# A change to a kernel

A Trainium2 kernel in raw Bass. Each change is traced through the code before it is run; then its result is given, and at the end why.

## The inputs

From the reference program:

~~~python
kernel_name = 'mk_vit_tower_d1_tok_img768_r4_52b52c'
~~~

The reference program's inputs, by name, type and shape:

~~~text
x: float32 [16, 96, 96, 3]
L0_tok_W_proj: float32 [768, 192]
L0_tok_b_proj: float32 [192]
L0_tok_pos_table: float32 [36, 192]
L0_attn_Wq: float32 [192, 384]
L0_attn_Wk: float32 [192, 384]
L0_attn_Wv: float32 [192, 192]
L0_attn_lambda_p: float32 [12, 1, 1]
L0_attn_Wo: float32 [192, 192]
L0_attn_bo: float32 [192]
L0_ffn_router_w: float32 [8, 192]
L0_ffn_probe_w: float32 [24, 192]
L0_ffn_router_emb: float32 [8, 24]
L0_ffn_fatigue: float32 [8]
L0_ffn_energy: float32 [8]
L0_ffn_w_fast1: float32 [8, 192, 768]
L0_ffn_w_slow1: float32 [8, 192, 768]
L0_ffn_h_fast1: float32 [8, 192, 768]
L0_ffn_m_gate1: float32 [8]
L0_ffn_b1: float32 [8, 768]
L0_ffn_w_fast2: float32 [8, 768, 192]
L0_ffn_w_slow2: float32 [8, 768, 192]
L0_ffn_h_fast2: float32 [8, 768, 192]
L0_ffn_m_gate2: float32 [8]
L0_ffn_b2: float32 [8, 192]
~~~

## The kernel

This version passes the check below. Parts that the changes do not touch are left out, as marked.

~~~python
from contextlib import ExitStack
import numpy as np
import concourse.bass as bass
from concourse import mybir
F32 = mybir.dt.float32
F32R = mybir.dt.float32r
F16 = mybir.dt.float16
I32 = mybir.dt.int32
U32 = mybir.dt.uint32
ALU = mybir.AluOpType
ACT = mybir.ActivationFunctionType
AX = mybir.AxisListType.X
IMAGES, SIDE, CH, PATCH = 16, 96, 3, 16
GRID = SIDE // PATCH
KEYS = GRID * GRID
TOK = IMAGES * KEYS
C = 192
KP = C // 2
PK = PATCH * PATCH * CH // 128
GROUPS = 2
GI = IMAGES // GROUPS
GT = TOK // GROUPS
TT = 96
NT = TOK // TT
TG = NT // GROUPS
HEADS, D = 12, 16
TRI = 3
ROWS = TRI * KEYS
NTRI = HEADS // TRI
QC = 4
E, HID = 8, 768
HC = HID // 128
CAP = 256
ST = CAP // 128
ROUNDS = -(-TOK // CAP)
XROW = C + 4
DR = 24
EPS = 1e-5
XS_PARTS = ((0, 1), (1, 2), (2, 4), (4, 8))
STAGES = 3
TOTALS_AT = ({1: 4, 2: 5, 4: 6, 5: 7}, {2: 4, 3: 5, 5: 6, 6: 7})
BEYOND = 4096.0
FALLBACK_LINKS = 12
SBANK = (4, 0)
QKBANK = ((2, 3, 0, 1), (0, 1, 2, 3))
W1N, W2N = 2 * HID, HC * C
_cols = {}
_next = 0
for _name, _n in (("ident", 128), ("before", TT), ("qmask", TRI), ("lam", NTRI),
                  ("energy", E), ("fatigue", E), ("iota", E), ("token", NT),
                  ("slot", E * ST), ("expert", E * ST), ("bo", C), ("bp", C), ("rw", 2 * E),
                  ("probeT", 2 * DR), ("probe", C), ("embT", E)):
    _cols[_name] = (_next, _next + _n)
    _next += _n
SMALL = _next
def build(nc, patches, pos, wqk, wvo, small, w1, w2, wsmall, b2, out):
    ctx = ExitStack()
    with ctx:
        def sb(name, shape, dt=F32):
            return ctx.enter_context(nc.sbuf_tensor(name, shape, dt))
        def sem(name):
            return ctx.enter_context(nc.semaphore(name))
        psum = ctx.enter_context(nc.psum_tensor("psum", [128, 8, 512], F32))
        bank = [psum[:, i, :] for i in range(8)]
        v_dram = nc.dram_tensor("v_rows", [2, TOK, C], F32, kind="Internal").ap()
        xs_dram = nc.dram_tensor("slot_rows", [E * CAP, XROW], F32, kind="Internal").ap()
        stage = sb("stage", [128, STAGES, 2 * W1N + 2 * W2N])
        wsm = sb("wsm", [128, E, HC + 2])
        ready = sb("ready", [128, 2, 2 * W1N + 2 * W2N], F32R)
        w1h = [ready[0:KP, s, 0:W1N].rearrange("p (k n) -> p k n", k=2) for s in range(2)]
        w1l = [ready[0:KP, s, W1N:2 * W1N].rearrange("p (k n) -> p k n", k=2) for s in range(2)]
        w2h = [ready[:, s, 2 * W1N:2 * W1N + W2N].rearrange("p (k n) -> p k n", k=HC) for s in range(2)]
        w2l = [ready[:, s, 2 * W1N + W2N:].rearrange("p (k n) -> p k n", k=HC) for s in range(2)]
        PW = TOK + C
        later = stage[:, 1:, :].rearrange("p s n -> p (s n)")
        pwraw = later[:, 0:PK * PW].rearrange("p (k n) -> p k n", k=PK)
        pwh = ready[:, 0, 0:PK * PW].rearrange("p (k n) -> p k n", k=PK)
        pwl = ready[:, 1, 0:PK * PW].rearrange("p (k n) -> p k n", k=PK)
        QKN = 2 * 2 * QC * 128
        VON = 2 * 2 * C
# ... lines 81 to 86 left out
        def small_of(name, rows=128):
            a, b = _cols[name]
            return sm[0:rows, a:b]
        ones = sb("ones", [128, 128])
        ones16 = sb("ones16", [TT, 128], F16)
        before16 = sb("before16", [TT, TT], F16)
# ... lines 93 to 103 left out
        QBN, KTN = 2 * QC * GI * 128, 2 * QC * GT
        q0 = sb("q0", [128, QBN], F16)
        k0 = sb("k0", [128, KTN], F16)
        qk1 = stage[:, 2, :].bitcast(F16)
        qb = [a.rearrange("p (s c b n) -> p s c b n", s=2, c=QC, b=GI) for a in (q0[:, :], qk1[:, 0:QBN])]
        kT = [a.rearrange("p (s c n) -> p s c n", s=2, c=QC) for a in (k0[:, :], qk1[:, QBN:QBN + KTN])]
        vrow = sb("vrow", [TT, TG, 2, C])
        vb = sb("vb", [128, GROUPS * GI * 2 * 2 * TRI * D])
        vbd = vb[0:2 * KEYS, :].rearrange("p (g b a j n) -> p g b a j n", g=GROUPS, b=GI, a=2, j=TRI)
        ex = sb("ex", [ROWS, 3, 2 * NTRI, KEYS])
        dif = sb("dif", [ROWS, 4, NTRI, KEYS])
# ... lines 115 to 166 left out
        small_in, pos_in, qk_in, vo_in, wsmall_in = (
            sem("small_in"), sem("pos_in"), sem("qk_in"), sem("vo_in"), sem("wsmall_in"))
        slow_in = [[sem(f"slow{p}_in{s}") for s in range(STAGES)] for p in (1, 2)]
        fast_in = [[sem(f"fast{p}_in{s}") for s in range(STAGES)] for p in (1, 2)]
        zero_there = sem("zero_there")
        zero_out, v_out, v_in = sem("zero_out"), [sem("v_out0"), sem("v_out1")], [sem("v_in0"), sem("v_in1")]
# ... lines 173 to 200 left out
        idx_done, rounds_done, sidx_done = sem("idx_done"), sem("rounds_done"), sem("sidx_done")
        w_added = [[sem(f"w{p}_added{s}") for s in range(STAGES)] for p in (1, 2)]
        w_sum = [sem("w1_sum"), sem("w2_sum")]
        w_hi = [sem("w1_hi"), sem("w2_hi")]
# ... lines 205 to 211 left out
        def at(eng, s, value):
            if not isinstance(value, int) or value > 0:
                eng.wait_ge(s, value)
# ... lines 215 to 217 left out
        def group(i):
            return i // TG, i % TG
        def bc(ap, axis, n):
            a = ap.unsqueeze(axis)
            shape = list(a.shape)
            shape[axis] = n
            return a.to_broadcast(shape)
        def qk_bank(n):
            return bank[QKBANK[n // (2 * QC)][n % 4]]
        def x2T_bank(i):
            return bank[3 if i < TG else 3 * (i % 2)]
        def wo_place(i):
            t = i % TG
            return bank[2 + t // 2][0:TT, t % 2 * C:(t % 2 + 1) * C]
        def xT_bank(i):
            return bank[4 if i == NT - 1 else 6 + i % 2]
        def v_bank(i):
            return bank[(2 if i < TG else 6) + i % 2]
        def pair_banks(u):
            return (bank[5], bank[4]) if u == IMAGES // 2 - 1 else (bank[6], bank[7])
        def outputs(u):
            first = 2 * u * KEYS - u // (GI // 2) * GT
            src = pair_banks(u)[1][0:KP, 0:4 * KEYS].rearrange("p (b k n) -> p k b n", b=2, k=2)
            return src, [oT[:, s, :, first:first + 2 * KEYS].rearrange("p k (b n) -> p k b n", b=2)
                         for s in range(2)]
        def staged(e, part):
            a = stage[0:KP, e % STAGES, 0:2 * W1N] if part == 0 else stage[:, e % STAGES, 2 * W1N:]
            return a.rearrange("p (a n) -> p a n", a=2)
        def staged_count(r, e):
            return ((E - 1 - e % STAGES) // STAGES + 1) * 16 * r + (e // STAGES + 1) * 16
        def gain_w(n, part):
            return wsm[0:(KP if part == 0 else 128), n % E, HC + part:HC + 1 + part]
        def rounds_of(eng):
            eng.wait_ge(rounds_done, 1)
            return eng.value_load(rounds_i[0:1, 0:1], min_val=1, max_val=ROUNDS)
        def more_rounds(eng, body):
            n = rounds_of(eng)
            with eng.If(n > 1):
                with eng.Fori(1, n) as r:
                    body(r)
            return n
        block = ctx.enter_context(nc.Block())
        @block.sync
        def _(sp):
# ... lines 262 to 268 left out
            def load(r, e, part, row):
                freed = (w_lo, w_sum)[row][part]
                if isinstance(r, int):
                    at(sp, freed, e - STAGES + 1)
                    if 0 < e < STAGES:
                        sp.wait_ge(pw_lo, PK)
                        sp.wait_ge(qk_lo0, 2)
# ... lines 276 to 278 left out
                else:
                    sp.wait_ge(freed, E * r + (e - STAGES + 1 if e >= STAGES else 0))
                sp.dma_start(staged(e, part)[:, row, :], (w1, w2)[part][e, :, row]) \
                  .then_inc((slow_in, fast_in)[row][part][e % STAGES], 16)
            def load_parts(e, *rows):
                for part in range(2):
                    for row in rows:
                        load(0, e, part, row)
            def v_store(g):
                sp.wait_ge(v_taken, TG * (g + 1))
                for s in range(2):
                    sp.dma_start(v_dram[s, g * GT:(g + 1) * GT, :].rearrange("(t p) c -> p t c", p=TT),
                                  vrow[:, :, s, :]).then_inc(v_out[g], 16)
            def v_blocks(g):
                sp.wait_ge(v_out[g], 32)
                for s in range(2):
                    sp.dma_start(vbd[s * KEYS:(s + 1) * KEYS, g].rearrange("p b a j n -> p b (a j n)"),
                                  v_dram[s, g * GT:(g + 1) * GT, :].rearrange("(b p) n -> p b n", p=KEYS)) \
                       .then_inc(v_in[g], 16)
            def sum_init(g):
                sp.wait_ge(h2_done, TG * (g + 1))
                sp.dma_start(out[g * GT:(g + 1) * GT, :].rearrange("(t p) c -> p t c", p=TT),
                              h[:, TG * g:TG * (g + 1), :]).then_inc(acc_init, 16)
            def load_slots(r):
                sp.wait_ge(scattered, (r + 1) * (2 * NT * 16))
                if isinstance(r, int):
                    sp.wait_ge(s_ready, IMAGES)
                for j, (a, b) in enumerate(XS_PARTS):
                    part = slice(a * ST, b * ST)
                    sp.dma_start(xs[:, part, :], xs_dram.rearrange("(n p) c -> p n c", p=128)[:, part, :]) \
                       .then_inc(xs_in[j], 16)
# ... lines 310 to 319 left out
            load(0, 3, 0, 0)
            sp.wait_ge(s_ready, GI)
            for place, first in ((b2b[0], 0), (b2b[1], B2_EARLY * C)):
                sp.dma_start(place, b2[:, first:first + place.shape[1]]
# ... lines 324 to 334 left out
            load(0, 4, 1, 0)
            load_parts(5, 1)
            load_parts(6, 1)
            load(0, 5, 0, 0)
            load(0, 6, 0, 0)
            load(0, 7, 0, 1)
            load(0, 5, 1, 0)
            load(0, 7, 0, 0)
            load(0, 7, 1, 1)
            load(0, 6, 1, 0)
            load(0, 7, 1, 0)
            def fallback(r):
                sp.wait_ge(yg_done, E * r)
                load_slots(r)
                for e in range(E):
                    for part in range(2):
                        for row in (1, 0):
                            load(r, e, part, row)
            more_rounds(sp, fallback)
        @block.tensor
        def _(pe):
            mm = nc.tensor.matmul
            def three(out_, a, b, start, stop):
                mm(out_, a[0], b[0], start=start, stop=False)
                mm(out_, a[0], b[1], start=False, stop=False)
                return mm(out_, a[1], b[0], start=False, stop=stop)
            def router_gains():
                pe.wait_ge(small_in, 16)
                pe.wait_ge(memset_done, 1)
                pe.wait_ge(emb_sq, 1)
                for k in range(2):
                    mm(bank[6][0:KP, k * E:(k + 1) * E], small_of("probe", DR)[:, k * KP:(k + 1) * KP],
                       small_of("embT", DR), start=True, stop=True)
                mm(bank[6][0:KP, 2 * E:3 * E], ones[0:DR, 0:KP], embsq[:, :], start=True, stop=True) \
                    .then_inc(gain_ps, 1)
            for k in range(PK):
                pe.wait_ge(pw_lo, k + 1)
                for i in range(NT):
                    last = three(bank[i][0:TT, 0:C],
                                 [a[:, k, i * TT:(i + 1) * TT] for a in (pwh, pwl)],
                                 [a[:, k, TOK:] for a in (pwh, pwl)], k == 0, k == PK - 1)
                    if k == PK - 1:
                        last.then_inc(emb_ready, 1)
                if k == PK - 2:
                    router_gains()
            def xT_tile(i):
                g, t = group(i)
                pe.wait_ge(xn_done, i + 1)
                if i < NT - 1:
                    at(pe, xT_lo, i - 1)
                if i == 0:
                    pe.wait_ge(gain_n2, 1)
                for k in range(2):
                    last = nc.tensor.transpose(xT_bank(i)[0:KP, k * TT:(k + 1) * TT],
                                               xnr[:, t, k * KP:(k + 1) * KP], ident[0:TT, 0:TT])
                last.then_inc(xT_ready, 1)
            def qk(g, m):
                n = 2 * QC * g + m
                if m == 0:
                    pe.wait_ge(xT_lo, TG * (g + 1))
                    pe.wait_ge(qk_lo0, 2)
                if m >= 4:
                    pe.wait_ge(qk_lo, n - 3)
                elif g:
                    pe.wait_ge(v_taken, TG)
                else:
                    pe.wait_ge(emb_taken, QKBANK[0][m] + 1)
                for k in range(2):
                    last = three(qk_bank(n)[:, 0:GT], [w[:, k, m % 2, m // 2, :] for w in wq],
                                 [xT[:, s, k, :] for s in range(2)], k == 0, k == 1)
                last.then_inc(qk_ready, 1)
# ... lines 406 to 421 left out
            def scores(b):
                g, bi = b // GI, b % GI
                at(pe, s_taken, b - 1)
                if b < 2:
# ... lines 426 to 431 left out
                for c in range(QC):
                    for t in range(2):
                        rows = slice(64 * t, 64 * t + 64)
                        o = psum[:, SBANK[b % 2] + t, c * KEYS:(c + 1) * KEYS]
                        last = three(o, [qb[g][rows, s, c, bi, :] for s in range(2)],
                                     [kT[g][rows, s, c, bi * KEYS:(bi + 1) * KEYS] for s in range(2)],
                                     True, True)
                last.then_inc(s_ready, 1)
            def dT_pair(u):
# ... lines 441 to 454 left out
            def pv_pair(u):
                g = u // (GI // 2)
                pe.wait_ge(dT_taken, u + 1)
                pe.wait_ge(v_in[g], 32)
# ... lines 459 to 461 left out
                for m in range(4):
                    bi = (2 * u + m // 2) % GI
                    for j in range(TRI):
                        last = mm(pair_banks(u)[1][2 * D * j:2 * D * (j + 1), m * KEYS:(m + 1) * KEYS],
                                  vbd[:, g, bi, m % 2, j, :],
                                  dT[:, u % 2, m, j * KEYS:(j + 1) * KEYS], start=True, stop=True)
                last.then_inc(pv_ready, 1)
            def wo(g):
                pe.wait_ge(oT_done, GI // 2 * (g + 1))
                at(pe, qk_lo, 4 * QC)
                at(pe, rt_taken, g)
                at(pe, x2T_taken, TG * g)
                for t in range(TG):
                    for k in range(2):
                        last = three(wo_place(t), [oT[:, s, k, t * TT:(t + 1) * TT] for s in range(2)],
                                     [w[:, k, 1, :] for w in wv], k == 0, k == 1)
                    if t:
                        last.then_inc(wo_ready, 1)
            def router(g):
# ... lines 481 to 484 left out
                for t in range(TG + 1):
# ... lines 486 to 494 left out
                    if t > 0:
                        i = TG * g + t - 1
                        pe.wait_ge(x2T_taken, i + 1)
                        for k in range(2):
                            last = mm(bank[2][0:TT, (t - 1) * (2 * E + DR):t * (2 * E + DR)],
                                      x2T[:, i % 2, k, :], rmat[:, k, :], start=(k == 0), stop=(k == 1))
                        last.then_inc(rt_ready, 1)
            def ranks(g):
# ... lines 503 to 505 left out
                at(pe, rank_taken, g)
                rb = bank[1]
                o = rb[0:TT, g * TG * E:(g + 1) * TG * E]
                mm(o, before16[:, :], hots[:, TG * g:TG * (g + 1), :].rearrange("p t e -> p (t e)"),
                   start=True, stop=False, skip_group_check=True)
                for j in range(TG * (g + 1) - 1):
                    first = max(j + 1, TG * g)
                    last = mm(rb[0:TT, first * E:(g + 1) * TG * E], ones16[:, 0:TT],
                              bc(hots[:, j, :], 1, TG * (g + 1) - first), start=False,
                              stop=(j == TG * (g + 1) - 2), skip_group_check=True)
                last.then_inc(rank_ready, 1)
            def counts():
                pe.wait_ge(oT_done, IMAGES // 2)
                for i in range(NT):
                    last = mm(bank[7][:, 0:E], ones16[:, :], hots[:, i, :], start=(i == 0), stop=(i == NT - 1))
                last.then_inc(count_ready, 1)
            for i in range(TG):
# ... lines 523 to 534 left out
            for b in range(IMAGES):
# ... lines 536 to 539 left out
                if b >= 4 and b % 2 == 0:
                    dT_pair((b - 4) // 2)
                if b == GI + 4:
                    wo(0)
            router(0)
# ... lines 545 to 553 left out
            def slot_rows(r, e):
                j = [a <= e < b for a, b in XS_PARTS].index(True)
                pe.wait_ge(xs_in[j], (r + 1) * 16)
                at(pe, xg_lo, E * r + e)
                if e == 0:
                    pe.wait_ge(s_taken, IMAGES)
                for k in range(2):
                    for s in range(ST):
                        last = nc.tensor.transpose(
                            bank[0][0:KP, k * CAP + s * 128:k * CAP + (s + 1) * 128],
                            xs[:, e * ST + s, k * KP:(k + 1) * KP], ident[:, :])
                last.then_inc(xg_ready, 1)
            def layer1(r, e, p):
# ... lines 567 to 573 left out
                for q in range(2):
                    for k in range(2):
                        last = three(bank[1 + p][:, q * CAP:(q + 1) * CAP],
                                     [w[e % 2][:, k, (2 * p + q) * 128:(2 * p + q + 1) * 128]
                                      for w in (w1h, w1l)],
                                     [xg[e % 2][:, s, k, :] for s in range(2)], k == 0, k == 1)
                last.then_inc(l1_ready, 1)
            def layer2(r, e, p):
# ... lines 582 to 590 left out
                for q in range(2):
                    for s in range(ST):
                        c = 2 * p + q
                        last = three(bank[4 + 2 * (e % 2) + s][:, 0:C],
                                     [a[e % 2][:, c, s * 128:(s + 1) * 128] for a in (hh, hl)],
                                     [w[e % 2][:, c, :] for w in (w2h, w2l)], c == 0, c == HC - 1)
# ... lines 597 to 611 left out
            def fallback(r):
                for e in range(E):
                    slot_rows(r, e)
                    for p in range(3):
                        layer1(r, e, p)
                    for p in range(3):
                        layer2(r, e, p)
            more_rounds(pe, fallback)
        @block.scalar
        def _(act):
# ... lines 622 to 630 left out
            def xT_high(i):
                g, t = group(i)
                act.wait_ge(xT_ready, i + 1)
                if i == TG:
                    act.wait_ge(v_ready, TG)
                nc.scalar.activation(xT[:, 0, :, t * TT:(t + 1) * TT],
                                     xT_bank(i)[0:KP, 0:2 * TT].rearrange("p (k n) -> p k n", k=2),
                                     ACT.Copy).then_inc(xT_hi, 1)
            def qk_high(g, m):
# ... lines 640 to 647 left out
                else:
                    src = src.rearrange("p (b n) -> p b n", b=GI)
                    for j in range(TRI):
                        last = nc.scalar.activation(
# ... lines 652 to 667 left out
            def exps(b):
                act.wait_ge(s_taken, b + 1)
                nc.scalar.activation(ex[:, b % 3], ex[:, b % 3], ACT.Exp).then_inc(exp_done, 1)
            def dT_copy(u):
                act.wait_ge(dT_ready, u + 1)
                at(act, pv_ready, u - 1)
                nc.scalar.activation(dT[:, u % 2],
                                     pair_banks(u)[0][0:2 * KEYS, 0:4 * ROWS].rearrange("p (m n) -> p m n", m=4),
                                     ACT.Copy).then_inc(dT_taken, 1)
            def output_high(u):
                act.wait_ge(pv_ready, u + 1)
                if u == GI // 2:
                    act.wait_ge(wo_ready, 2)
                src, halves = outputs(u)
                nc.scalar.activation(halves[0], src, ACT.Copy).then_inc(oT_hi, 1)
            def x2T_copy(i):
                act.wait_ge(x2T_ready, i + 1)
                at(act, rt_ready, i - 1)
                nc.scalar.activation(x2T[:, i % 2],
                                     x2T_bank(i)[0:KP, 0:2 * TT].rearrange("p (k n) -> p k n", k=2),
                                     ACT.Copy).then_inc(x2T_taken, 1)
            def gap_exp(g):
                act.wait_ge(gap_done, g + 1)
                nc.scalar.activation(gt[:, 1, :], gt[:, 0, :], ACT.Exp).then_inc(gexp_done, 1)
            def w_high(r, e, part):
                n = E * r + e
                act.wait_ge(w_sum[part], n + 1)
                if isinstance(r, int) and n < 2:
                    act.wait_ge(emb_ready, NT)
                if part == 0:
                    at(act, l1_ready, 3 * (n - 1))
                    src = staged(e, 0)[:, 0, :]
                    dst = w1h[e % 2].rearrange("p k n -> p (k n)")
                else:
                    at(act, y_ready, n - 1)
                    src = staged(e, 1)[:, 0, :]
                    dst = w2h[e % 2].rearrange("p k n -> p (k n)")
                nc.scalar.activation(dst, src, ACT.Copy).then_inc(w_hi[part], 1)
            for i in range(TG):
                xT_high(i)
            for m in range(2 * QC):
                qk_high(0, m)
            for i in range(TG):
                v_rows(i)
            for i in range(TG, NT):
                xT_high(i)
            w_high(0, 0, 0)
            for m in range(2 * QC):
                qk_high(1, m)
                if m % 2 and m // 2 < TG:
                    v_rows(TG + m // 2)
            w_high(0, 0, 1)
            for b in range(IMAGES):
                exps(b)
                if b >= 4 and b % 2 == 0:
                    dT_copy((b - 4) // 2)
                if b >= 5 and b % 2:
                    output_high((b - 5) // 2)
            for i in range(TG):
                x2T_copy(i)
            dT_copy(IMAGES // 2 - 2)
            dT_copy(IMAGES // 2 - 1)
            output_high(IMAGES // 2 - 2)
            output_high(IMAGES // 2 - 1)
            gap_exp(0)
            for i in range(TG, NT):
                x2T_copy(i)
            w_high(0, 1, 0)
            gap_exp(1)
            def slot_high(r, e):
                n = E * r + e
                act.wait_ge(xg_ready, n + 1)
                at(act, l1_ready, 3 * (n - 1))
                nc.scalar.activation(xg[e % 2][:, 0], bank[0][0:KP, :].rearrange("p (k n) -> p k n", k=2),
                                     ACT.Copy).then_inc(xg_hi, 1)
            def hidden(r, e, p):
                n = E * r + e
                j = 3 * n + p
                slot = (3 * e + p) % 2
                act.wait_ge(l1_ready, j + 1)
                at(act, sq_done, j - 1)
                if isinstance(r, int) and j == 0:
                    act.wait_ge(wsmall_in, 16)
                for q in range(2):
                    last = nc.scalar.activation(
                        relu[slot][:, q * CAP:(q + 1) * CAP], bank[1 + p][:, q * CAP:(q + 1) * CAP],
                        ACT.Relu, bias=wsm[:, e, 2 * p + q:2 * p + q + 1])
                last.then_inc(relu_done, 1)
                act.wait_ge(relu_done, j + 1)
                at(act, h_lo, j - 1)
                nc.scalar.activation(hsq[slot], relu[slot], ACT.Square).then_inc(sq_done, 1)
            def gated(r, e):
                n = E * r + e
                act.wait_ge(y_taken, n + 1)
                act.wait_ge(sidx_done, r + 1)
                at(act, added, (n - 1) * ST * 16)
                for s in range(ST):
                    last = nc.scalar.activation(yg[e % 2][:, s, :], yb[:, s, :], ACT.Copy,
                                                scale=sgate[:, e * ST + s:e * ST + s + 1])
                last.then_inc(yg_done, 1)
            w_high(0, 1, 1)
            slot_high(0, 0)
            for s in range(E + 1):
                if 2 <= s + 1 < E:
# ... lines 772 to 784 left out
            def fallback(r):
                for e in range(E):
                    w_high(r, e, 0)
                    w_high(r, e, 1)
                    slot_high(r, e)
                    for p in range(3):
                        hidden(r, e, p)
                    gated(r, e)
            more_rounds(act, fallback)
        @block.vector
        def _(dve):
            vec = nc.vector
            links = [0]
            def link(ins, r=0):
                links[0] += 1
                ins.then_inc(dve_self, 1)
                dve.wait_ge(dve_self, links[0] + (0 if isinstance(r, int) else (r - 1) * FALLBACK_LINKS))
            def low(dst, src, hi):
                return vec.tensor_tensor(dst, src, hi.bitcast(F32), ALU.subtract)
# ... lines 804 to 809 left out
            vec.tensor_copy(before16[:, :], small_of("before", TT)).then_inc(consts16, 1)
            dve.wait_ge(memset_done, 1)
            vec.tensor_copy(ones16[:, :], ones[0:TT, :]).then_inc(consts16, 1)
            vec.tensor_tensor(lconst[:, :], small_of("energy", TT), small_of("fatigue", TT), ALU.subtract) \
                .then_inc(dve_self, 1)
# ... lines 815 to 817 left out
            dve.wait_ge(gain_ps, 1)
            link(vec.tensor_copy(align[:, :, :], bank[6][0:KP, 0:3 * E].rearrange("p (k e) -> p k e", k=3)))
            vec.tensor_scalar(gain[:, 1, :], align[:, 2, :], 1e-24, None, ALU.max).then_inc(gain_n2, 1)
            link(vec.tensor_scalar(lconst[:, :], lconst[:, :], 0.1, None, ALU.mult))
            def router_matrix():
                dve.wait_ge(gain_pow, 2)
                link(vec.tensor_scalar(gain[:, 2, :], gain[:, 2, :], 1.0, 0.02 / C, ALU.add, ALU.mult))
                for k in range(2):
                    vec.tensor_tensor(rmat[:, k, 0:E], small_of("rw", KP)[:, k * E:(k + 1) * E],
                                      gain[:, 2, :], ALU.add)
                    vec.scalar_tensor_tensor(rmat[:, k, E:2 * E], align[:, k, :], 0.02,
                                             gain[:, 3, :], ALU.mult, ALU.mult)
                    last = vec.tensor_copy(rmat[:, k, 2 * E:], small_of("probeT", KP)[:, k * DR:(k + 1) * DR])
                last.then_inc(rmat_done, 1)
            def projection_low(k):
                n = slice(k * (QKN // 2), (k + 1) * (QKN // 2))
                dve.wait_ge(qk_hi0, 1)
                low(fr[0:KP, 1, n], qkraw[:, n], fr[0:KP, 0, n]).then_inc(qk_lo0, 1)
            def row_stats(ln, i, bnk, done):
                vec.tensor_tensor(h[:, i, :], bnk[0:TT, 0:C], h[:, i, :], ALU.add).then_inc(done, 1)
            def stats1(ln, i):
                vec.bn_stats(stats[:, ln, i, :], h[:, i, :]).then_inc(dve_self, 1)
                links[0] += 1
            def stats2(ln, i):
                vec.bn_aggr(mv[:, ln, i, :], stats[:, ln, i, :]).then_inc(mv_done, 1)
            def normalise(dst, ln, i):
                return vec.tensor_scalar(dst, h[:, i, :], mv[:, ln, i, 0:1], rstd[:, ln, i:i + 1],
                                         ALU.subtract, ALU.mult)
            def embedded(g):
                for i in range(TG * g, TG * g + TG):
                    dve.wait_ge(emb_ready, i + 1)
                    row_stats(0, i, bank[i], emb_taken)
                if g == 0:
                    embedded_stats(0)
            def embedded_stats(g):
                dve.wait_ge(emb_taken, TG * (g + 1))
                for i in range(TG * g, TG * g + TG):
                    stats1(0, i)
                dve.wait_ge(dve_self, links[0])
                for i in range(TG * g, TG * g + TG):
                    stats2(0, i)
            def ln1(g):
                dve.wait_ge(rstd_done, g + 1)
                if g:
                    dve.wait_ge(xT_ready, TG)
                for t in range(TG):
                    normalise(xnr[:, t, :], 0, TG * g + t).then_inc(xn_done, 1)
            def xT_low(i):
                g, t = group(i)
                dve.wait_ge(xT_hi, i + 1)
                vec.tensor_tensor(xT[:, 1, :, t * TT:(t + 1) * TT],
                                  xT_bank(i)[0:KP, 0:2 * TT].rearrange("p (k n) -> p k n", k=2),
                                  xT[:, 0, :, t * TT:(t + 1) * TT].bitcast(F32), ALU.subtract) \
                    .then_inc(xT_lo, 1)
            def qk_low(g, m):
# ... lines 873 to 878 left out
                else:
                    src = src.rearrange("p (b n) -> p b n", b=GI)
                    for j in range(TRI):
                        cols = slice(j * KEYS, (j + 1) * KEYS)
                        last = vec.scalar_tensor_tensor(
                            qb[g][:, 1, c, :, cols], src, qmask[:, j:j + 1], qb[g][:, 0, c, :, cols],
# ... lines 885 to 901 left out
            def softmax_sum(b):
                dve.wait_ge(exp_done, b + 1)
                vec.reduce_sum(den[:, b % 2, :], ex[:, b % 3], AX).then_inc(den_done, 1)
            def softmax_scale(b):
                dve.wait_ge(den_done, b + 1)
                at(dve, dif_done, b - 2)
                vec.reciprocal(rec[:, b % 3, :], den[:, b % 2, :]).then_inc(rec_done, 1)
            def output_low(u):
                dve.wait_ge(oT_hi, u + 1)
                src, halves = outputs(u)
                vec.tensor_tensor(halves[1], src, halves[0].bitcast(F32), ALU.subtract).then_inc(oT_done, 1)
            def residual(g):
                if g == 0:
                    dve.wait_ge(h_biased, 1)
                for i in range(TG * g, TG * g + TG):
                    dve.wait_ge(wo_ready, 2 * g + 1 + i % TG // 2)
                    row_stats(1, i, wo_place(i), h2_done)
                dve.wait_ge(h2_done, TG * (g + 1))
                for i in range(TG * g, TG * g + TG):
                    stats1(1, i)
                dve.wait_ge(dve_self, links[0])
                for i in range(TG * g, TG * g + TG):
                    stats2(1, i)
            def ln2(g):
                dve.wait_ge(rstd_done, GROUPS + g + 1)
                for i in range(TG * g, TG * g + TG):
                    normalise(xrow[:, i, 0:C], 1, i).then_inc(x2_done, 1)
            def route_probe(g):
                dve.wait_ge(rt_ready, TG * (g + 1))
                vec.tensor_copy(rsc[:, :, :], bank[2][0:TT, 0:TG * (2 * E + DR)]
                                .rearrange("p (t n) -> p t n", t=TG)).then_inc(rt_taken, 1)
                dve.wait_ge(rt_taken, g + 1)
                link(vec.tensor_tensor(usq[:, :, :], rsc[:, :, 2 * E:], rsc[:, :, 2 * E:], ALU.mult))
                link(vec.reduce_sum(un[:, 0, :], usq[:, :, :], AX))
                vec.tensor_scalar(un[:, 1, :], un[:, 0, :], 1e-24, None, ALU.max).then_inc(un_clamped, 1)
            def route_choose(g):
                dve.wait_ge(un_pow, g + 1)
                link(vec.tensor_tensor(logit[:, :, :], rsc[:, :, E:2 * E], bc(un[:, 0, :], 2, E), ALU.mult))
                link(vec.tensor_tensor(logit[:, :, :], logit[:, :, :], rsc[:, :, 0:E], ALU.add))
                link(vec.tensor_tensor(logit[:, :, :], logit[:, :, :], bc(lconst[:, :], 1, TG), ALU.add))
                for t in range(TG):
                    vec.max(top[:, t, :], logit[:, t, :]).then_inc(dve_self, 1)
                links[0] += TG
                dve.wait_ge(dve_self, links[0])
                vec.tensor_tensor(gt[:, 0, :], top[:, :, 1], top[:, :, 0], ALU.subtract).then_inc(gap_done, 1)
            def route_gates(g):
                for t in range(TG):
                    vec.max_index(topi[:, t, :], top[:, t, :], logit[:, t, :]).then_inc(dve_self, 1)
                links[0] += TG
                dve.wait_ge(dve_self, links[0])
                tiles = slice(TG * g, TG * (g + 1))
                link(vec.tensor_copy(topf[:, tiles, :], topi[:, :, 0:2]))
                link(vec.tensor_tensor(
                    hot[:, :, :], bc(small_of("iota", TT), 1, 2 * TG),
                    bc(topf[:, tiles, :].rearrange("p t k -> p (t k)"), 2, E), ALU.is_equal))
                two = hot[:, :, :].rearrange("p (t k) e -> p t k e", k=2)
                vec.tensor_tensor(hots[:, tiles, :], two[:, :, 0, :], two[:, :, 1, :], ALU.add) \
                    .then_inc(hots_done, 1)
                link(vec.tensor_scalar(base[:, tiles, :], topf[:, tiles, :], float(CAP), None, ALU.mult))
                dve.wait_ge(gexp_done, g + 1)
                link(vec.tensor_scalar(gt[:, 2, :], gt[:, 1, :], 1.0, None, ALU.add))
                link(vec.reciprocal(gt[:, 3, :], gt[:, 2, :]))
                link(vec.tensor_tensor(xrow[:, tiles, C + 1], gt[:, 1, :], gt[:, 3, :], ALU.mult))
                vec.tensor_copy(xrow[:, tiles, C + 3], topf[:, tiles, 0])
                vec.tensor_tensor(xrow[:, tiles, C + 2], gt[:, 3, :], xrow[:, tiles, C + 1], ALU.subtract) \
                    .then_inc(row_done, 1)
            def route_rank(g):
                tiles = slice(TG * g, TG * (g + 1))
                dve.wait_ge(rank_ready, g + 1)
                src = bank[1][0:TT, g * TG * E:(g + 1) * TG * E].rearrange("p (t e) -> p t e", t=TG)
                vec.tensor_tensor(rk[:, :, :, :], hot[:, :, :].rearrange("p (t k) e -> p t k e", k=2),
                                  bc(src, 2, 2), ALU.mult).then_inc(rank_taken, 1)
                dve.wait_ge(rank_taken, g + 1)
                link(vec.reduce_sum(rank[:, tiles, :], rk[:, :, :, :], AX))
                place_rows(tiles, 0)
            def place_rows(tiles, r):
                a, b = rank[:, tiles, :], base[:, tiles, :]
                link(vec.tensor_scalar(live[:, 0, tiles, :], a, 0.0, None, ALU.is_ge), r)
                link(vec.scalar_tensor_tensor(live[:, 1, tiles, :], a, float(CAP), live[:, 0, tiles, :],
                                              ALU.is_lt, ALU.mult), r)
                link(vec.scalar_tensor_tensor(place[:, tiles, :], a, -BEYOND, b, ALU.add, ALU.add), r)
                link(vec.tensor_tensor(place[:, tiles, :], place[:, tiles, :], live[:, 1, tiles, :],
                                       ALU.mult), r)
                vec.tensor_scalar(idx[:, tiles, :], place[:, tiles, :], BEYOND, None, ALU.add) \
                    .then_inc(idx_done, 1)
            def count_rounds():
                dve.wait_ge(count_ready, 1)
                vec.tensor_copy(cnt[:, :], bank[7][:, 0:E]).then_inc(count_taken, 1)
                dve.wait_ge(count_taken, 1)
                link(vec.reduce_max(rounds_f[:, 0:1], cnt[:, :], AX))
                link(vec.tensor_scalar(rounds_f[:, 1:2], rounds_f[:, 0:1], float(CAP), 1.0,
                                       ALU.is_gt, ALU.add))
                for k in range(2, ROUNDS):
                    link(vec.tensor_scalar(rounds_f[:, 2:3], rounds_f[:, 0:1], float(k * CAP), None,
                                           ALU.is_gt))
                    link(vec.tensor_tensor(rounds_f[:, 1:2], rounds_f[:, 1:2], rounds_f[:, 2:3], ALU.add))
                vec.tensor_copy(rounds_i[:, :], rounds_f[:, 1:2]).then_inc(rounds_done, 1)
            def slots(r):
# ... lines 1000 to 1011 left out
                vec.tensor_tensor(sgate[:, :], sgate[:, :], xs[:, :, C + 1], ALU.add).then_inc(sidx_done, 1)
            def w_total(r, e, part):
                dve.wait_ge(slow_in[part][e % STAGES], staged_count(r, e))
                dve.wait_ge(w_added[part][e % STAGES], staged_count(r, e))
                if isinstance(r, int) and e == 0:
                    dve.wait_ge(wsmall_in, 16)
                w = staged(e, part)
                vec.scalar_tensor_tensor(w[:, 0, :], w[:, 0, :], gain_w(e, part), w[:, 1, :],
                                         ALU.mult, ALU.add).then_inc(w_sum[part], 1)
            def w_low(r, e, part):
                dve.wait_ge(w_hi[part], E * r + e + 1)
                hi, lo = ((w1h, w1l), (w2h, w2l))[part]
                flat = "p k n -> p (k n)"
                low(lo[e % 2].rearrange(flat), staged(e, part)[:, 0, :], hi[e % 2].rearrange(flat)) \
                    .then_inc(w_lo[part], 1)
            def slot_low(r, e):
                dve.wait_ge(xg_hi, E * r + e + 1)
                low(xg[e % 2][:, 1], bank[0][0:KP, :].rearrange("p (k n) -> p k n", k=2),
                    xg[e % 2][:, 0]).then_inc(xg_lo, 1)
            def hidden_halves(r, e, p):
                n = E * r + e
                j = 3 * n + p
                src = hsq[(3 * e + p) % 2].rearrange("p (q n) -> p q n", q=2)
                cs = slice(2 * p, 2 * p + 2)
                dve.wait_ge(sq_done, j + 1)
                at(dve, y_ready, n - 1)
                vec.tensor_copy(hh[e % 2][:, cs, :], src).then_inc(h_hi, 1)
                dve.wait_ge(h_hi, j + 1)
                low(hl[e % 2][:, cs, :], src, hh[e % 2][:, cs, :]).then_inc(h_lo, 1)
            def output_biased(r, e):
                n = E * r + e
                dve.wait_ge(y_ready, n + 1)
                if isinstance(r, int) and n == 0:
                    dve.wait_ge(b2_in, 32)
                at(dve, yg_done, n)
                late = e >= B2_EARLY
                first = (e - late * B2_EARLY) * C
                both = slice(4 + 2 * (e % 2), 4 + 2 * (e % 2) + ST)
                vec.tensor_tensor(yb, psum[:, both, 0:C], bc(b2b[late][:, first:first + C], 1, ST), ALU.add) \
                    .then_inc(y_taken, 1)
# ... lines 1052 to 1057 left out
            projection_low(1)
            xT_low(2)
            embedded(1)
            embedded_stats(1)
            for m in range(2 * QC):
                qk_low(0, m)
                if m == 1:
                    w_total(0, 0, 0)
                if m == 3:
                    ln1(1)
                if m == 5:
                    router_matrix()
            for i in range(TG, NT):
                xT_low(i)
            w_total(0, 0, 1)
            w_low(0, 0, 0)
            for m in range(2 * QC):
                qk_low(1, m)
            for b in range(IMAGES):
                softmax_top(b)
                if b >= 6 and b % 2 == 0:
                    output_low((b - 6) // 2)
                if b == GI + 5:
                    residual(0)
                if b == GI + 6:
                    ln2(0)
            softmax_sum(IMAGES - 1)
            softmax_scale(IMAGES - 1)
            output_low(IMAGES // 2 - 3)
            route_probe(0)
            w_low(0, 0, 1)
            output_low(IMAGES // 2 - 2)
            output_low(IMAGES // 2 - 1)
            route_choose(0)
            residual(1)
            route_gates(0)
            ln2(1)
            route_rank(0)
            w_total(0, 1, 0)
            route_probe(1)
            route_choose(1)
            route_gates(1)
            route_rank(1)
            count_rounds()
            w_low(0, 1, 0)
            w_total(0, 1, 1)
            w_total(0, 2, 0)
            w_low(0, 1, 1)
            w_total(0, 2, 1)
            w_total(0, 3, 0)
            slot_low(0, 0)
            w_total(0, 3, 1)
            for s in range(E + 1):
                if s >= 2:
                    output_biased(0, s - 2)
                if s < E:
                    hidden_halves(0, s, 0)
                if s == 0:
                    slots(0)
                if s + 1 < E:
                    slot_low(0, s + 1)
                if s in TOTALS_AT[0]:
                    w_total(0, TOTALS_AT[0][s], 0)
                if s < E:
                    hidden_halves(0, s, 1)
                if 2 <= s < E:
                    w_low(0, s, 1)
                if s in TOTALS_AT[1]:
                    w_total(0, TOTALS_AT[1][s], 1)
                if s < E:
                    hidden_halves(0, s, 2)
            output_biased(0, E - 1)
            before = links[0]
            def fallback(r):
                dve.wait_ge(scattered, r * (2 * NT * 16))
                link(vec.tensor_scalar(rank[:, :, :], rank[:, :, :], -float(CAP), None, ALU.add), r)
                place_rows(slice(0, NT), r)
                dve.wait_ge(added, r * (E * ST * 16))
                link(vec.tensor_scalar(cnt[:, :], cnt[:, :], -float(CAP), None, ALU.add), r)
                slots(r)
                for e in range(E):
                    w_total(r, e, 0)
                    w_total(r, e, 1)
                    w_low(r, e, 1)
                    slot_low(r, e)
                    for p in range(3):
                        hidden_halves(r, e, p)
# ... lines 1145 to 1148 left out
        def _(pool):
            gp = nc.gpsimd
            links = [0]
            def link(ins):
                links[0] += 1
                ins.then_inc(pool_self, 1)
                pool.wait_ge(pool_self, links[0])
            gp.memset(ones[:, :], 1.0).then_inc(memset_done, 1)
            gp.memset(nhalf[:, :], -0.5)
            link(gp.memset(phalf[:, :], 0.5))
# ... lines 1159 to 1166 left out
            def hold(k):
                gp.tensor_tensor(held[:, k:k + 1], zero[0:1, 0:1], zero[0:1, 1:2], ALU.add)
            def inverse_std(ln, g):
                tiles = slice(TG * g, TG * (g + 1))
                pool.wait_ge(mv_done, (ln * GROUPS + g + 1) * TG)
                link(gp.tensor_scalar(rstd[:, ln, tiles], mv[:, ln, tiles, 1], EPS, 1.0, ALU.add, ALU.mult))
                gp.tensor_tensor(rstd[:, ln, tiles], rstd[:, ln, tiles], nhalf[0:TT, 0:TG], ALU.pow) \
                    .then_inc(rstd_done, 1)
            def difference(b):
                pool.wait_ge(rec_done, b + 1)
                if b == 0:
                    pool.wait_ge(lam_done, 1)
                link(gp.tensor_tensor(rec[:, b % 3, NTRI:], rec[:, b % 3, NTRI:], lam[:, :], ALU.mult))
                link(gp.tensor_tensor(ex[:, b % 3], ex[:, b % 3], bc(rec[:, b % 3, :], 2, KEYS), ALU.mult))
                at(pool, dT_ready, (b - 4) // 2 + 1 if b >= 4 else 0)
                gp.tensor_tensor(dif[:, b % 4], ex[:, b % 3, 0:NTRI], ex[:, b % 3, NTRI:], ALU.subtract) \
                    .then_inc(dif_done, 1)
            def w_add(r, e, part):
                pool.wait_ge(fast_in[part][e % STAGES], staged_count(r, e))
                if not isinstance(r, int):
                    hold((part + 1) * E + e)
                pool.dma_start(staged(e, part)[:, 1, :], (w1, w2)[part][e, :, 2], accum_op=ALU.add) \
                    .then_inc(w_added[part][e % STAGES], 16)
            def w_low(r, e, part):
                pool.wait_ge(w_hi[part], E * r + e + 1)
                hi, lo = ((w1h, w1l), (w2h, w2l))[part]
                flat = "p k n -> p (k n)"
                gp.tensor_tensor(lo[e % 2].rearrange(flat), staged(e, part)[:, 0, :],
                                 hi[e % 2].rearrange(flat).bitcast(F32), ALU.subtract).then_inc(w_lo[part], 1)
            def probe_norm(g):
                pool.wait_ge(un_clamped, g + 1)
                gp.tensor_tensor(un[:, 0, :], un[:, 1, :], nhalf[0:TT, 0:TG], ALU.pow).then_inc(un_pow, 1)
            def scatter(i, k):
                pool.indirect_dma_start(
                    xs_dram, bass.IndirectOffsetOnAxis(ap=idx[:, i, k:k + 1], axis=0), xrow[:, i, :], None,
                    bounds_check=E * CAP - 1, oob_is_err=False).then_inc(scattered, 16)
            def add_rows(r, e):
                n = E * r + e
                pool.wait_ge(yg_done, n + 1)
                at(pool, added, n * ST * 16)
                pool.wait_ge(acc_init, (GROUPS + 1) * 16)
                if not isinstance(r, int):
                    hold(e)
                for s in range(ST):
                    j = e * ST + s
                    pool.indirect_dma_start(
                        out, bass.IndirectOffsetOnAxis(ap=sidx[:, j:j + 1], axis=0),
                        yg[e % 2][:, s, :], None, compute_op=ALU.add).then_inc(added, 16)
            def scatter_rows(g, part):
                pool.wait_ge(idx_done, g + 1)
                pool.wait_ge(row_done, g + 1)
                for j in part:
                    scatter(TG * g + j // 2, j % 2)
            inverse_std(0, 0)
            w_add(0, 0, 0)
            pool.wait_ge(vo_hi, 1)
            gp.tensor_tensor(fr[0:KP, 1, QKN:QKN + VON], voraw, fr[0:KP, 0, QKN:QKN + VON].bitcast(F32),
                             ALU.subtract).then_inc(vo_lo, 1)
            inverse_std(0, 1)
            pool.wait_ge(gain_n2, 1)
            gp.tensor_tensor(gain[:, 2, :], align[:, 2, :], phalf[0:KP, :], ALU.pow).then_inc(gain_pow, 1)
            gp.tensor_tensor(gain[:, 3, :], gain[:, 1, :], nhalf[0:KP, :], ALU.pow).then_inc(gain_pow, 1)
            w_add(0, 0, 1)
            pool.wait_ge(qk_lo0, 2)
            pool.wait_ge(vo_lo, 1)
            gp.memset(qb[1][:, :, :, :, ROWS:].rearrange("p a c b n -> p (a c b) n"), 0.0).then_inc(q_zeroed, 1)
            pool.dma_start(xs_dram.rearrange("(n p) c -> p n c", p=128), bc(zero[:, :], 1, E * ST)) \
                .then_inc(zero_out, 16)
            pool.wait_ge(xn_done, NT)
            gp.tensor_tensor(h[:, :, :], h[:, :, :], bc(small_of("bo", TT), 1, NT), ALU.add) \
                .then_inc(h_biased, 1)
            for b in range(IMAGES):
                difference(b)
                if b == GI + 4:
                    inverse_std(1, 0)
            probe_norm(0)
            pool.wait_ge(zero_out, 16)
            for part in range(2):
                w_add(0, 1, part)
            inverse_std(1, 1)
            w_add(0, STAGES, 0)
            for part in range(2):
                w_add(0, 2, part)
            scatter_rows(0, range(0, TG))
            probe_norm(1)
            scatter_rows(0, range(TG, 2 * TG))
            w_add(0, STAGES, 1)
            scatter_rows(1, range(2 * TG))
            pool.wait_ge(xs_in[1], 16)
            for s in range(E + 2):
                if STAGES < s + 3 < E:
                    w_add(0, s + 3, 0)
                if 2 <= s + 1 < E:
                    w_low(0, s + 1, 0)
                if STAGES < s + 3 < E:
                    w_add(0, s + 3, 1)
                if s >= 2:
                    add_rows(0, s - 2)
            def fallback(r):
                pool.wait_ge(idx_done, GROUPS + r)
                for j in range(len(XS_PARTS)):
                    pool.wait_ge(xs_in[j], r * 16)
                hold(3 * E)
                for i in range(NT):
                    for k in range(2):
                        scatter(i, k)
                for e in range(E):
                    w_add(r, e, 0)
                    w_add(r, e, 1)
                    w_low(r, e, 0)
                    add_rows(r, e)
            n = more_rounds(pool, fallback)
            pool.wait_ge(added, n * (E * ST * 16))
            hold(3 * E + 1)
_INPUTS = ("patches", "pos", "wqk", "wvo", "small", "w1", "w2", "wsmall", "b2")
def kernel(**inputs):
    import concourse.bacc as bacc
    from concourse.bass_utils import run_bass_kernel_spmd as run
    a = {k: np.asarray(v) for k, v in inputs.items()}
    f = "L0_ffn_"
    x = a["x"].reshape(IMAGES, GRID, PATCH, GRID, PATCH, CH).transpose(2, 4, 5, 0, 1, 3)
    chunks = lambda m, n: m.reshape(n, m.shape[0] // n, *m.shape[1:]).swapaxes(0, 1)
# ... lines 1289 to 1291 left out
    arrays["pos"] = chunks(np.tile(a["L0_tok_pos_table"], (IMAGES, 1)), NT)
# ... lines 1293 to 1312 left out
    def put(name, value):
        lo, hi = _cols[name]
        s[0:value.shape[0], lo:hi] = value.reshape(value.shape[0], -1)
    p = np.arange(128)[:, None]
    put("ident", np.eye(128, dtype=np.float32))
    put("before", np.triu(np.ones((TT, TT), np.float32), 1))
    head = lambda q, n: (q // D == n) & (q < TRI * D)
    put("qmask", np.where(head(p % 64, np.arange(TRI)), np.float32(D ** -0.5), np.float32(0)))
    put("lam", np.repeat(a["L0_attn_lambda_p"].reshape(NTRI, TRI).T, KEYS, axis=0))
    put("energy", np.tile(a[f + "energy"], (128, 1)))
    put("fatigue", np.tile(a[f + "fatigue"], (128, 1)))
    put("iota", np.tile(np.arange(E, dtype=np.float32), (128, 1)))
# ... lines 1325 to 1327 left out
    put("expert", np.tile((n // ST).astype(np.float32), (128, 1)))
    put("bo", np.tile(a["L0_attn_bo"], (128, 1)))
    put("bp", np.tile(a["L0_tok_b_proj"], (128, 1)))
# ... lines 1331 to 1337 left out
    ins = [nc.dram_tensor(k, v.shape, mybir.dt.from_np(v.dtype), kind="ExternalInput").ap()
           for k, v in arrays.items()]
    out = nc.dram_tensor("out_rows", (TOK + CAP, C), F32, kind="ExternalOutput").ap()
# ... lines 1341 to 1344 left out
~~~

## The check

Each version is built for the chip and then run in the instruction-level simulator with its race detector on. The run must end, and the outputs must be finite and agree with the reference within bounds. A version can fail by a data race, a semaphore race, a deadlock, NaN or inf, wrong values, a read of memory that it has not written, or a refusal by the build. The simulator fills memory that was never written with NaN and refuses most reads of bytes that still belong to an earlier tile. The race detector takes semaphore waits and drains, with what follows from them, as order. Queue order serves between TensorE's matmuls and transposes, except in the row-tile case below; on another engine it does not order a compute instruction's write after an earlier compute instruction's read, whatever the distance. It also counts as data races, when nothing orders them, two engines on one PSUM bank and 32-partition quadrant, reads included; two matmuls from different row tiles of one tiling mode into one bank and quadrant; and two Pool instructions in which different Q7 cores both read or both write the same 16 partitions, the cores being counted from each operand's start partition. A wait on an engine's compute instruction covers its earlier compute instructions. Most reads of SBUF or PSUM bytes last written under another tensor's name are refused, padding included.

## Change 1, to the kernel above

~~~diff
--- before.py
+++ after.py
@@ -944,7 +944,7 @@
                 links[0] += TG
                 dve.wait_ge(dve_self, links[0])
                 vec.tensor_tensor(gt[:, 0, :], top[:, :, 1], top[:, :, 0], ALU.subtract).then_inc(gap_done, 1)
-            def route_gates(g):
+            def route_experts(g):
                 for t in range(TG):
                     vec.max_index(topi[:, t, :], top[:, t, :], logit[:, t, :]).then_inc(dve_self, 1)
                 links[0] += TG
@@ -958,6 +958,8 @@
                 vec.tensor_tensor(hots[:, tiles, :], two[:, :, 0, :], two[:, :, 1, :], ALU.add) \
                     .then_inc(hots_done, 1)
                 link(vec.tensor_scalar(base[:, tiles, :], topf[:, tiles, :], float(CAP), None, ALU.mult))
+            def route_gates(g):
+                tiles = slice(TG * g, TG * (g + 1))
                 dve.wait_ge(gexp_done, g + 1)
                 link(vec.tensor_scalar(gt[:, 2, :], gt[:, 1, :], 1.0, None, ALU.add))
                 link(vec.reciprocal(gt[:, 3, :], gt[:, 2, :]))
@@ -1090,15 +1092,17 @@
             output_low(IMAGES // 2 - 1)
             route_choose(0)
             residual(1)
+            route_experts(0)
+            ln2(1)
             route_gates(0)
-            ln2(1)
             route_rank(0)
-            w_total(0, 1, 0)
             route_probe(1)
             route_choose(1)
+            route_experts(1)
             route_gates(1)
             route_rank(1)
             count_rounds()
+            w_total(0, 1, 0)
             w_low(0, 1, 0)
             w_total(0, 1, 1)
             w_total(0, 2, 0)
@@ -1247,9 +1251,9 @@
             w_add(0, STAGES, 0)
             for part in range(2):
                 w_add(0, 2, part)
-            scatter_rows(0, range(0, TG))
+            scatter_rows(0, range(0, 1))
             probe_norm(1)
-            scatter_rows(0, range(TG, 2 * TG))
+            scatter_rows(0, range(1, 2 * TG))
             w_add(0, STAGES, 1)
             scatter_rows(1, range(2 * TG))
             pool.wait_ge(xs_in[1], 16)
~~~

### Trace

1. Hunks in order.
 - Hunks 1 and 2 split `route_gates(g)`. `route_experts(g)` keeps `topi`, `topf`, `hot`, `hots`, `base` and `hots_done`. The new `route_gates(g)` redefines `tiles`, waits on `gexp_done` and writes `gt[:, 2:4]`, `xrow` columns C+1 to C+3 and `row_done`.
 - Hunk 3 reorders the Vector queue. `ln2(1)` now stands between experts(0) and gates(0), and `w_total(0, 1, 0)` moves from before `route_probe(1)` to after `count_rounds()`.
 - Hunk 4 makes the Pool issue scatter j=0 alone before `probe_norm(1)`, then j=1..5.

2. Constants: TOK = 16·36 = 576, NT = 6, TG = 3, E = 8, STAGES = 3.

3. The split. Does gates(g) still have its inputs? `topf` is written by a `link(...)` inside experts, so it is complete before `hot` is formed and long before `vec.tensor_copy(xrow[:, tiles, C + 3], topf[:, tiles, 0])`. `gt[:, 1, :]` comes from ScalarE's `gap_exp` and is held by `dve.wait_ge(gexp_done, g + 1)`. `links[0]` is a shared list counted in call order, so each `link` still waits on its own total. `ln2(1)` only increments `x2_done`, so it does not disturb that count. Closed.

4. `ln2(1)` ahead of gates(0). It waits `rstd_done` ≥ GROUPS + 1 + 1 = 4, from the Pool's `inverse_std(1, 1)`, which needs `mv_done` ≥ 12, given by `residual(1)` earlier in the Vector queue. In the Pool queue, `probe_norm(0)` precedes it and needs `un_clamped` ≥ 1 from `route_probe(0)`, also earlier. `w_add(0, 1, part)` there waits on `fast_in` for expert 1, whose load wait `at(sp, freed, e - STAGES + 1)` has the value -1 and is skipped. Nothing in this chain needs gates(0). `ln2` writes `xrow[:, i, 0:C]` for i = 3..5, while gates(0) writes columns C+1 to C+3 of tiles 0..2, so the bytes are disjoint. Closed.

5. `w_total(0, 1, 0)` moved: who consumes its increment? `w_total` ends in `.then_inc(w_sum[part], 1)`. For part 0 the printed Vector order calls (0,0,0) inside the first `qk_low` loop, which makes `w_sum[0]` = 1. The next call is (0,1,0), making it 2. That second call now comes after `route_gates(1)`, `route_rank(1)` and `count_rounds()`.

6. ScalarE side, which the diff does not touch:
 `for i in range(TG, NT): x2T_copy(i)`, then `w_high(0, 1, 0)`, then `gap_exp(1)`.
 `w_high(0, 1, 0)` has n = 8·0 + 1 = 1 and executes `act.wait_ge(w_sum[part], n + 1)`, that is `w_sum[0]` ≥ 2. Until this is met, the ScalarE stream does not reach `gap_exp(1)`.

7. Does the Vector stream need `gap_exp(1)` before it reaches the moved call? Its order is now:
 - `route_probe(1)` and `route_choose(1)`, the latter giving `gap_done` = 2;
 - `route_experts(1)`;
 - `route_gates(1)`, which begins with `dve.wait_ge(gexp_done, g + 1)`, that is `gexp_done` ≥ 2.
 `gexp_done` is incremented by `gap_exp` alone: `gap_exp(0)` brings it to 1 and `gap_exp(1)` to 2. So the Vector stream stands at `gexp_done` ≥ 2 while ScalarE stands at `w_sum[0]` ≥ 2, and the only supplier of each lies behind the other's wait.

8. Could another increment break the cycle? The other calls of `w_total` for part 0, (0,2,0), (0,3,0), `TOTALS_AT` and the one in `fallback`, all follow in the Vector queue. The Pool's `w_add` increments `w_added`, not `w_sum`; SP only waits on `w_sum`. The omitted Vector lines 1052 to 1057 precede the printed (0,0,0) call. The old order put `w_total(0, 1, 0)` before `route_probe(1)`, so `w_sum[0]` reached 2 before the Vector stream waited for the second gap exponent. The Trainium skill's architecture overview gives each engine its own instruction stream, with semaphores as the synchronization between them, so nothing else releases either wait.

9. Could the run stall earlier? `route_gates(0)` needs `gexp_done` ≥ 1. `gap_exp(0)` precedes `w_high(0, 1, 0)` on ScalarE and follows `output_high` copies whose producers precede it. `route_rank(0)` needs `rank_ready` from `ranks(0)`, partly omitted, but its printed input `hots` is produced in experts(0), earlier than before. No earlier stall is shown.

10. Hunk 4. `scatter_rows(0, range(0, 1))` waits `idx_done` ≥ 1 and `row_done` ≥ 1, and issues (tile 0, k 0). The second call issues j = 1..5. The total stays 2·TG = 6 for the group, so `scattered` still reaches 2·NT·16 = 192 when all run. `probe_norm(1)` being earlier only helps `un_pow`. Closed.

11. Forecast: the first and certain fault is the two-engine cycle, Vector at `gexp_done` ≥ 2 and ScalarE at `w_sum[0]` ≥ 2. It holds on every schedule, since both orders are fixed program orders. No race or value fault is found before it. The run should not end.

Verdict before the run: it deadlocks (chance of passing: 2 in 100).

### Result

The version deadlocked.

~~~text
DeadlockException: Deadlock detected!
simulate(): machine quiescent with 17 timeline(s) still parked — deadlock:
  core 0 I-1279: parked on SemWait { wait: SyncWait { sync_type: semaphore, id: 131, ant_name: Some("xs_in0"), wait_mode: sem_ge_imm, wait_value: Some(16), wait_reg: None }, receive_overhead_ns: 12 }
  core 0 I-132: parked on SemWait { wait: SyncWait { sync_type: semaphore, id: 205, ant_name: Some("w1_sum"), wait_mode: sem_ge_imm, wait_value: Some(2), wait_reg: None }, receive_overhead_ns: 0 }
  core 0 I-3019: parked on SemWait { wait: SyncWait { sync_type: semaphore, id: 205, ant_name: Some("w1_sum"), wait_mode: sem_ge_imm, wait_value: Some(2), wait_reg: None }, receive_overhead_ns: 4 }
  core 0 I-4171: parked on SemWait { wait: SyncWait { sync_type: semaphore, id: 189, ant_name: Some("gexp_done"), wait_mode: sem_ge_imm, wait_value: Some(2), wait_reg: None }, receive_overhead_ns: 7 }
[cut]
~~~

## Trying a fix

Step 7 found this cycle. I-3019 or I-132 is `w_high(0, 1, 0)` at `w1_sum` 2, the other likely a left-out SP load; `gexp_done` 2 is `route_gates(1)`. The cut message's `xs_in0` wait is downstream. `w_total(0, 1, 0)` must precede `route_gates(1)`; other hunks stay.

~~~diff
--- before.py
+++ after.py
@@ -1100,8 +1100,8 @@
             route_choose(1)
             route_experts(1)
+            w_total(0, 1, 0)
             route_gates(1)
             route_rank(1)
             count_rounds()
-            w_total(0, 1, 0)
             w_low(0, 1, 0)
             w_total(0, 1, 1)
~~~

The failing run reached `gexp_done` 2 with `w1_sum` below 2, so everything through `route_experts(1)` completes without the moved total. Its `w_added` input comes from a Pool call before `probe_norm(1)`. Then `w_high(0, 1, 0)` and `gap_exp(1)` proceed, and the total still follows both routing steps. The increment count is unchanged. A race hidden behind the deadlock, from the reordered routing or scatters, remains possible but none shows in the printed lines. Chance of passing: 91 in 100.

The patched version passed the check.

The run confirms that `w_total(0, 1, 0)` before `route_gates(1)` cures the cycle (not run on a chip). The patch gives up part of the late placing: the total again precedes `route_gates(1)`, `route_rank(1)` and `count_rounds()`, and stays behind `route_probe(1)`, `route_choose(1)` and `route_experts(1)`. The cause's "must precede" is too strong: `gap_exp(1)` before `w_high(0, 1, 0)` would also break this cycle. The SP load and the "downstream" `xs_in0` wait rest on left-out lines. No other hunk was tested alone.

## Why change 1 failed

The rule: an increment may not stand behind a wait that itself depends on that increment. It comes from the code's waits, with the Trainium skill's architecture overview, by which engines synchronize only through semaphores. Before the change, `w_total(0, 1, 0)` ahead of `route_probe(1)` protected the ScalarE order. A chip would hang too (not run): the skill's page on debugging hangs lists unsatisfiable semaphore waits as a cause.

The trace in hindsight. The forecast was right, by the right cause; steps 5 to 7 decided it.

Step 9 is false where it says `hots` "is produced in experts(0), earlier than before": for group 0 that code stands directly after `residual(1)` in both versions, so its place in the queue is unchanged.

Step 9 also touched the partly omitted `ranks`, and its account of the `output_high` producers rests on `dT_pair` and `pv_pair`, partly left out. The parked wait for the second `gexp_done` settles that doubt: the Vector stream had passed the first group's gates.

To carry over. When a producing call is moved later in one engine's program, list each consumer of its semaphore and check that no increment the producer's engine now awaits first depends, directly or through other engines, on that consumer's wait.
